# A change to a kernel

A Trainium2 kernel in Tile for eight cores. Each change is traced through the code before it is run; then its result is given, and at the end why.

## The inputs

From the reference program:

~~~python
kernel_name = 'mk_flamingo_gated_d2_seqx_r4_d0dbe0'
~~~

The reference program's inputs, by name, type and shape, before any split over the cores:

~~~text
x: bfloat16 [4, 512, 512]
ctx_512: bfloat16 [4, 512, 128]
g_xattn: bfloat16 [2]
g_ffn: bfloat16 [2]
L0_ffn_w_gate: bfloat16 [512, 8]
L0_ffn_w_gate_up: bfloat16 [8, 512, 512]
L0_ffn_w_down: bfloat16 [8, 256, 512]
L0_ffn_w_sh_gate_up: bfloat16 [512, 2048]
L0_ffn_w_sh_down: bfloat16 [1024, 512]
L1_ffn_gate_w: bfloat16 [512, 32]
L1_ffn_wg: bfloat16 [32, 512, 192]
L1_ffn_wu: bfloat16 [32, 512, 192]
L1_ffn_wd: bfloat16 [32, 192, 512]
L1_ffn_sg: bfloat16 [512, 384]
L1_ffn_su: bfloat16 [512, 384]
L1_ffn_sd: bfloat16 [384, 512]
~~~

## The kernel

This version passes the check below.

~~~python
from concourse import mybir
import concourse.bass as bass
from concourse.masks import make_identity
ACT = mybir.ActivationFunctionType
ALU = mybir.AluOpType
AX = mybir.AxisListType
BF = mybir.dt.bfloat16
F32 = mybir.dt.float32
HF = mybir.dt.float16
T = 128
NP = 2
NS = 12
def input_shard_spec():
    return {
        "x": (("core_a", "core_b"), "hbm", None),
        "ctx_512": (("core_a", "core_b"), None, None),
    }
def kernel(tc, ins, outs):
    nc = tc.nc
    mm = nc.tensor.matmul
    from contextlib import ExitStack
    with ExitStack() as es:
        wp = es.enter_context(tc.sbuf_pool(name="wp", bufs=1))
        cp = es.enter_context(tc.sbuf_pool(name="cp", bufs=1))
        kp = es.enter_context(tc.sbuf_pool(name="kp", bufs=2))
        ps = es.enter_context(tc.psum_pool(name="ps", bufs=1))
        es2 = ExitStack()
        ps2 = es2.enter_context(tc.psum_pool(name="ps2", bufs=1))
        x = ins["x"].rearrange("b s f -> (b s) f")
        ctx = ins["ctx_512"].rearrange("b s f -> (b s) f")
        ctxs = cp.tile([128, 4, 128], BF, name="ctxs")
        nc.sync.dma_start(out=ctxs[:], in_=ctx.rearrange("(k p) f -> p k f", p=128))
        xin = cp.tile([128, NP, 512], BF, name="xin", tag="xin")
        nc.scalar.dma_start(out=xin[:], in_=x.rearrange("(t p) f -> p t f", p=128))
        gat = cp.tile([128, 4], BF, name="gat")
        nc.scalar.dma_start(out=gat[:, 0:2], in_=ins["g_xattn"][:].partition_broadcast(128))
        nc.scalar.dma_start(out=gat[:, 2:4], in_=ins["g_ffn"][:].partition_broadcast(128))
        wr0 = cp.tile([128, 4, 8], BF, name="wr0")
        nc.scalar.dma_start(out=wr0[:], in_=ins["L0_ffn_w_gate"].rearrange("(p k) e -> p k e", k=4))
        wr1 = cp.tile([128, 4, 32], BF, name="wr1")
        nc.scalar.dma_start(out=wr1[:], in_=ins["L1_ffn_gate_w"].rearrange("(p k) e -> p k e", k=4))
        slots = []
        for e in range(8):
            w = wp.tile([128, 4608], BF, name=f"L0_{e}", tag=f"P{NS - 8 + e}")
            slots.append(w)
        gu0 = [w[:, 0:2048].rearrange("p (k f) -> p k f", k=4) for w in slots]
        wd0 = [w[:, 2048:3072].rearrange("p (j f) -> p j f", j=2) for w in slots]
        sgu = [[slots[2 * k + h][:, 3072:4096] for h in range(2)] for k in range(4)]
        sd0 = [w[:, 4096:4608] for w in slots]
        shg = ins["L0_ffn_w_sh_gate_up"].rearrange("(p k) f -> p k f", k=4)
        for e in range(8):
            nc.sync.dma_start(out=slots[e][:, 3072:4096], in_=shg[:, e // 2, 1024 * (e % 2):1024 * (e % 2) + 1024])
        for e in range(8):
            nc.sync.dma_start(out=sd0[e], in_=ins["L0_ffn_w_sh_down"][128 * e:128 * e + 128, :])
        for e in range(8):
            nc.sync.dma_start(out=gu0[e], in_=ins["L0_ffn_w_gate_up"][e].rearrange("(p k) f -> p k f", k=4))
            nc.sync.dma_start(out=wd0[e], in_=ins["L0_ffn_w_down"][e].rearrange("(j p) h -> p j h", p=128))
        sg1 = wp.tile([128, 4, 384], BF, name="sg1")
        su1 = wp.tile([128, 4, 384], BF, name="su1")
        sd1 = wp.tile([128, 3, 512], BF, name="sd1")
        nc.sync.dma_start(out=sg1[:], in_=ins["L1_ffn_sg"].rearrange("(p k) f -> p k f", k=4))
        nc.sync.dma_start(out=su1[:], in_=ins["L1_ffn_su"].rearrange("(p k) f -> p k f", k=4))
        nc.sync.dma_start(out=sd1[:], in_=ins["L1_ffn_sd"].rearrange("(j p) h -> p j h", p=128))
        wg1, wu1, wd1 = [], [], []
        for q in range(16):
            w = wp.tile([128, 4608], BF, name=f"L1_{q}", tag=f"P{q % NS}")
            g = w[:, 0:1536].rearrange("p (z k f) -> p z k f", z=2, k=4)
            u = w[:, 1536:3072].rearrange("p (z k f) -> p z k f", z=2, k=4)
            d = w[:, 3072:4608].rearrange("p (j h) -> p j h", j=3)
            wg1.append(g)
            wu1.append(u)
            wd1.append(d)
            for z in range(2):
                nc.sync.dma_start(out=g[:, z], in_=ins["L1_ffn_wg"][2 * q + z].rearrange("(p k) f -> p k f", k=4))
                nc.sync.dma_start(out=u[:, z], in_=ins["L1_ffn_wu"][2 * q + z].rearrange("(p k) f -> p k f", k=4))
                nc.sync.dma_start(out=d[64 * z:64 * z + 64], in_=ins["L1_ffn_wd"][2 * q + z].rearrange("(j p) h -> p j h", p=64))
        idb = cp.tile([128, 128], BF, name="idb")
        make_identity(nc, idb[:])
        idh = cp.tile([128, 128], HF, name="idh")
        nc.vector.tensor_copy(idh[:], idb[:])
        idf = cp.tile([128, 128], F32, name="idf")
        nc.vector.tensor_copy(idf[:], idb[:])
        wr0f = cp.tile([128, 4, 8], F32, name="wr0f")
        nc.vector.tensor_copy(wr0f[:], wr0[:])
        wr1f = cp.tile([128, 4, 32], F32, name="wr1f")
        nc.vector.tensor_copy(wr1f[:], wr1[:])
        mhalf = cp.tile([128, 1], F32, name="mhalf")
        nc.gpsimd.memset(mhalf[:], -0.5)
        msk = cp.tile([128, 8], F32, name="msk")
        nc.gpsimd.memset(msk[:], 1.0)
        nc.gpsimd.affine_select(msk[:], msk[:], pattern=[[-16, 8]], compare_op=ALU.is_ge, fill=0.0, base=0, channel_multiplier=1)
        nc.gpsimd.affine_select(msk[:], msk[:], pattern=[[16, 8]], compare_op=ALU.is_ge, fill=0.0, base=15, channel_multiplier=-1)
        tg = cp.tile([128, 4], F32, name="tg")
        nc.scalar.activation(tg[:], gat[:], ACT.Tanh)
        kn = ps2.tile([128, 4, 128], BF, name="kn", tag="g", bufs=3)
        for k in range(4):
            nc.tensor.transpose(kn[:, k, :], ctxs[:, k, :], idb[:])
        kT = kp.tile([128, 512], BF, name="kT", tag="a", bufs=3)
        nc.vector.tensor_copy(kT[:], kn[:].rearrange("p k f -> p (k f)"))
        KT = cp.tile([128, 8, 512], BF, name="KT")
        for v in range(8):
            nc.vector.tensor_scalar(KT[:, v, :], kT[:], msk[:, v:v + 1], None, op0=ALU.mult)
        V = cp.tile([128, 4, 8, 32], BF, name="V")
        nc.gpsimd.memset(V[:], 1.0)
        nc.vector.tensor_copy(V[:, :, :, 0:16], ctxs[:].rearrange("p k (v d) -> p k v d", v=8))
        flags = {}
        cbs0 = {}
        owner = [None]
        spawned = []
        def until(f):
            while f not in flags:
                yield 0, 0.3
        joint = []
        pvd = ps.tile([128, 512], F32, name="pvd", tag="pv", bufs=1)
        nc.vector.memset(pvd[:], 0.0)
        x32 = []
        stt = {}
        for t in range(NP):
            xt = cp.tile([128, 512], F32, name=f"x32_{t}")
            nc.vector.tensor_copy(xt[:], xin[:, t, :])
            x32.append(xt)
        def stats(t, lo=0, hi=4):
            if lo == 0:
                stt[t] = kp.tile([128, 4, 6], F32, name="st", tag=f"st{t}")
            for c in range(lo, hi):
                nc.vector.bn_stats(stt[t][:, c, :], x32[t][:, 128 * c:128 * c + 128])
        def layernorm(t, dt=HF):
            mv = kp.tile([128, 2], F32, name="mv")
            nc.vector.bn_aggr(mv[:], stt[t][:])
            ve = kp.tile([128, 1], F32, name="ve")
            nc.vector.tensor_scalar_add(ve[:], mv[:, 1:2], 1e-5)
            rs = kp.tile([128, 1], F32, name="rs")
            nc.gpsimd.tensor_tensor(rs[:], ve[:], mhalf[:], op=ALU.pow)
            yield 0, 1.3, 1
            xn = kp.tile([128, 512], HF, name="xn") if dt == HF else cp.tile([128, 512], F32, name="xnf", tag="xin")
            xo, xi = xn[:], x32[t][:]
            if dt == HF:
                xo = xn[:].rearrange("p (g v d) -> p v g d", g=4, v=8)
                xi = xi.rearrange("p (v g d) -> p v g d", g=4, v=8)
            nc.vector.tensor_scalar(xo, xi, mv[:, 0:1], rs[:], op0=ALU.subtract, op1=ALU.mult)
            yield 0, 0.8, 1
            return xn
        def transposed32(xn, dst):
            pt = ps2.tile([128, 4, 128], F32, name="ptf", tag="S", bufs=3)
            for c in range(4):
                nc.tensor.transpose(pt[:, c, :], xn[:, c::4], idf[:])
            xf = kp.tile([128, 4, 128], F32, name="xf", bufs=1)
            nc.vector.tensor_copy(xf[:], pt[:])
            nc.scalar.copy(dst, pt[:])
            return xf
        def transposed(xn, strided):
            pt = ps2.tile([128, 4, 128], HF, name="pt", tag="S", bufs=3)
            for c in range(4):
                src = xn[:, c::4] if strided else xn[:, 128 * c:128 * c + 128]
                nc.tensor.transpose(pt[:, c, :], src, idh[:])
            xT = kp.tile([128, 4, 128], HF, name="xT")
            nc.vector.tensor_copy(xT[:], pt[:])
            return xT
        def attention(L, t, go=None, done=None):
            xn = yield from layernorm(t)
            qT = transposed(xn, False)
            yield 0.3, 0.5
            while go is not None and go not in flags:
                yield 0, 0.3
            pend = []
            def pv_step(p):
                v, kt, e, pv = p
                for g in range(4):
                    mm(pv[:, 4 * (v % 2) + g, 0:17], e[:, g, :], V[:, kt, v, 0:17],
                       start=(v % 2 == 0 and kt == 0 and g == 0),
                       stop=(v % 2 == 1 and kt == 3 and g == 3), skip_group_check=True)
                if kt == 3 and v % 2 == 1:
                    c = v // 2
                    rec = kp.tile([128, 8], F32, name="rec")
                    nc.vector.reciprocal(rec[:], pv[:, :, 16])
                    tmp = kp.tile([128, 8, 16], F32, name="tmp")
                    nc.vector.scalar_tensor_tensor(tmp[:], pv[:, :, 0:16], tg[:, L:L + 1],
                                                   rec[:].unsqueeze(2).broadcast_to([128, 8, 16]), op0=ALU.mult, op1=ALU.mult)
                    xs = x32[t][:, 128 * c:128 * c + 128]
                    nc.vector.tensor_tensor(xs, xs, tmp[:].rearrange("p h d -> p (h d)"), op=ALU.add)
                    stats(t, c, c + 1)
            for v in range(8):
                pv = pvd[:, 256 * (v // 2 % 2):256 * (v // 2 % 2) + 256].rearrange("p (h d) -> p h d", h=8)
                for kt in range(4):
                    S = ps2.tile([128, 4, T], F32, name="S", tag="S", bufs=3)
                    mm(S[:].rearrange("p g t -> p (g t)"), KT[:, v, kt * 128:kt * 128 + 128],
                       qT[:].rearrange("p g t -> p (g t)"), start=True, stop=True)
                    e = kp.tile([128, 4, T], BF, name="e", tag="e", bufs=5)
                    nc.scalar.activation(e[:], S[:], ACT.Exp, scale=0.25)
                    if owner[0] is None:
                        owner[0] = (L, t)
                    if len(pend) >= 2 and owner[0] == (L, t):
                        pv_step(pend.pop(0))
                    pend.append((v, kt, e, pv))
                    yield 0.37, 0.3 * (kt % 2), 1
            if done:
                flags[done] = 1
            yield 0, 0.6, 1
            while owner[0] not in (None, (L, t)):
                yield 0, 0.2, 1
            for p in pend:
                pv_step(p)
            owner[0] = None
            yield 0.3, 1.6, 1
        def router0(t, xT):
            lg = ps2.tile([128, 8], F32, name="lg", tag="S", bufs=3)
            for k in range(4):
                mm(lg[:], xT[:, k, :], wr0f[:, k, :], start=(k == 0), stop=(k == 3))
            l = kp.tile([128, 8], F32, name="l")
            nc.scalar.copy(l[:], lg[:])
            yield 0.4, 1.0, 1
            m8 = kp.tile([128, 8], F32, name="m8")
            nc.vector.max(m8[:], l[:])
            nm = kp.tile([128, 1], F32, name="nm")
            nc.vector.tensor_scalar_mul(nm[:], m8[:, 0:1], -1.0)
            ex = kp.tile([128, 8], F32, name="ex")
            nc.scalar.activation(ex[:], l[:], ACT.Exp, bias=nm[:])
            yield 0, 1.5, 1
            em = kp.tile([128, 8], F32, name="em")
            sm = kp.tile([128, 1], F32, name="sm")
            nc.vector.scalar_tensor_tensor(em[:], l[:], m8[:, 1:2], ex[:], op0=ALU.is_ge, op1=ALU.mult, accum_out=sm[:])
            rr = kp.tile([128, 1], F32, name="rr")
            nc.vector.reciprocal(rr[:], sm[:])
            cb = kp.tile([128, 8], F32, name="cb")
            nc.vector.tensor_scalar_mul(cb[:], em[:], rr[:])
            for h in range(2):
                cx = kp.tile([128, 4, 128], HF, name="cx", tag="cx", bufs=1)
                nc.vector.tensor_copy(cx[:], cb[:, 4 * h:4 * h + 4].unsqueeze(2).broadcast_to([128, 4, 128]))
                yield 0, 1.3, 1
                pc = ps2.tile([128, 4, T], F32, name="pc", tag="S", bufs=3)
                for e in range(4):
                    mm(pc[:, e, :], cx[:, e, :], idh[:], start=True, stop=True)
                nc.scalar.copy(cbs0[t][:, 4 * h:4 * h + 4, :], pc[:])
                yield 0.27, 0.4, 1
            flags[f"cb{t}"] = 1
        def router1(t, xT):
            lg = ps2.tile([128, 32], F32, name="lg", tag="S", bufs=3)
            for k in range(4):
                mm(lg[:], xT[:, k, :], wr1f[:, k, :], start=(k == 0), stop=(k == 3))
            l = kp.tile([128, 32], F32, name="l1")
            nc.scalar.copy(l[:], lg[:])
            th = kp.tile([128, 32], F32, name="th1")
            nc.scalar.activation(th[:], lg[:], ACT.Tanh, scale=0.5)
            yield 0.4, 1.0, 1
            m8 = kp.tile([128, 8], F32, name="m8")
            nc.vector.max(m8[:], l[:])
            nc.vector.tensor_scalar(th[:], th[:], 0.5, 0.5, op0=ALU.mult, op1=ALU.add)
            em = kp.tile([128, 32], F32, name="em1")
            sm = kp.tile([128, 1], F32, name="sm")
            nc.vector.scalar_tensor_tensor(em[:], l[:], m8[:, 5:6], th[:], op0=ALU.is_ge, op1=ALU.mult, accum_out=sm[:])
            nc.vector.tensor_scalar_add(sm[:], sm[:], 1e-20)
            rr = kp.tile([128, 1], F32, name="rr")
            nc.vector.reciprocal(rr[:], sm[:])
            cb = kp.tile([128, 32], F32, name="cb1")
            nc.vector.tensor_scalar_mul(cb[:], em[:], rr[:])
            for h in range(4):
                cx = kp.tile([128, 8, 64], HF, name="cx1", tag="cx1", bufs=2)
                nc.vector.tensor_copy(cx[:], cb[:, 8 * h:8 * h + 8].unsqueeze(2).broadcast_to([128, 8, 64]))
                yield 0, 1.3, 1
                pc = ps2.tile([128, 4, T], F32, name="pc", tag="S", bufs=3)
                for e in range(4):
                    mm(pc[:, e, :], cx[:, 2 * e:2 * e + 2, :].rearrange("p a b -> p (a b)"), idh[:], start=True, stop=True)
                nc.scalar.copy(cbs1[:, 4 * h:4 * h + 4, t, :], pc[:])
                yield 0.27, 0.4, 1
            flags[f"cr{t}"] = 1
        def silu_mul(gu, cbs):
            n, w = gu.shape[1], gu.shape[3]
            th = kp.tile([128, n, w], F32, name="th", tag="th")
            nc.scalar.activation(th[:], gu[:, :, 0, :], ACT.Tanh, scale=0.5)
            nc.vector.scalar_tensor_tensor(th[:], th[:], 1.0, gu[:, :, 0, :], op0=ALU.add, op1=ALU.mult)
            a = kp.tile([128, n, w], HF, name="a", tag="a", bufs=3)
            nc.vector.scalar_tensor_tensor(a[:], th[:], 0.5, gu[:, :, 1, :], op0=ALU.mult, op1=ALU.mult)
            if cbs is not None:
                nc.vector.tensor_tensor(a[:], a[:], cbs, op=ALU.mult)
            return a
        def pipeline(units):
            gus, acts = {}, {}
            N = len(units)
            for n in range(N + 2):
                first = True
                if n < N:
                    gen = units[n][0]()
                    while True:
                        try:
                            y = next(gen)
                        except StopIteration as ex:
                            gus[n] = ex.value
                            break
                        if first and 1 <= n and y[0] > 0:
                            acts[n - 1] = silu_mul(gus.pop(n - 1), units[n - 1][1])
                            first = False
                        yield y
                elif n == N:
                    acts[n - 1] = silu_mul(gus.pop(n - 1), units[n - 1][1])
                if n >= 2:
                    yield from units[n - 2][2](acts.pop(n - 2))
        def ffn0(t, go=None):
            xn = yield from layernorm(t, F32)
            xT = kp.tile([128, 4, 128], HF, name="xT")
            xf = transposed32(xn, xT[:])
            yield 1.1, 0.7, 1
            cbs0[t] = cbs = kp.tile([128, 8, T], HF, name="cbs", bufs=2)
            spawned.append(router0(t, xf))
            if go:
                yield from until(go)
            def shared(grp):
                def gu_fn():
                    gu = ps2.tile([128, 2, 2, T], F32, name="gu", tag="g", bufs=3)
                    for m in range(2):
                        for z in range(2):
                            for k in range(4):
                                lw = sgu[k][z][:, (2 * grp + m) * 128:(2 * grp + m) * 128 + 128]
                                mm(gu[:, m, z, :], lw, xT[:, k, :], start=(k == 0), stop=(k == 3))
                        yield 0.53, 0
                    return gu
                def down(a):
                    for m in range(2):
                        mm(acc[:], a[:, m, :], sd0[2 * grp + m], start=(grp == 0 and m == 0), stop=False)
                    yield 0.53, 0
                return gu_fn, None, down
            def routed(e):
                def gu_fn():
                    yield from until(f"cb{t}")
                    gu = ps2.tile([128, 2, 2, T], F32, name="gu", tag="g", bufs=3)
                    for m in range(2):
                        for z in range(2):
                            for k in range(4):
                                lw = gu0[e][:, k, 256 * z + m * 128:256 * z + m * 128 + 128]
                                mm(gu[:, m, z, :], lw, xT[:, k, :], start=(k == 0), stop=(k == 3))
                        yield 0.53, 0
                    return gu
                def down(a):
                    for m in range(2):
                        mm(acc[:], a[:, m, :], wd0[e][:, m, :], start=False, stop=(e == 7 and m == 1))
                    yield 0.53, 0
                return gu_fn, cbs[:, e, :].unsqueeze(1).broadcast_to([128, 2, T]), down
            acc = ps.tile([128, 512], F32, name="acc", tag="acc", bufs=1)
            yield from pipeline([shared(g) for g in range(4)] + [routed(e) for e in range(8)])
            nc.vector.scalar_tensor_tensor(x32[t][:], acc[:], tg[:, 2:3], x32[t][:], op0=ALU.mult, op1=ALU.add)
            stats(t)
            yield 0, 2.4, 1
        xT2 = kp.tile([128, 4, 2, T], HF, name="xT2", bufs=1)
        cbs1 = cp.tile([128, 16, 2, T], HF, name="cbs1")
        accs = {}
        accn = {0: 0, 1: 0}
        def f1_group(q, js, ts):
            w = len(ts) * T
            xs = [xT2[:, k, ts[0]:ts[-1] + 1] for k in range(4)]
            def gu_fn():
                if q is not None:
                    for t in ts:
                        yield from until(f"cr{t}")
                if joint:
                    gu = joint[0].tile([128, 3, 2, 256], F32, name="gu", tag="G", bufs=2)
                else:
                    gu = ps2.tile([128, 2, 2, T], F32, name="gu", tag="g", bufs=3)
                gu = gu[:, 0:len(js), :, 0:w]
                for n, j in enumerate(js):
                    for z in range(2):
                        for k in range(4):
                            if q is None:
                                mm(gu[:, n, z, :], (sg1, su1)[z][:, k, 128 * j:128 * j + 128], xs[k], start=(k == 0), stop=(k == 3))
                            else:
                                for hf in range(2):
                                    mm(gu[64 * hf:64 * hf + 64, n, z, :], (wg1, wu1)[z][q][:, hf, k, 64 * j:64 * j + 64], xs[k],
                                       start=(k == 0), stop=(k == 3))
                    yield 0.53 * len(ts), 0
                return gu
            def down(a):
                for n, j in enumerate(js):
                    wd = sd1[:, j, :] if q is None else wd1[q][:, j, :]
                    for m, t in enumerate(ts):
                        if t not in accs:
                            accs[t] = ps.tile([128, 512], F32, name=f"acc{t}", tag="acc" if t == 0 else "pv", bufs=1)
                        accn[t] += 1
                        mm(accs[t][:], a[:, n, m * T:m * T + T], wd, start=(accn[t] == 1), stop=(accn[t] == 51))
                    if accn[ts[0]] == 51 and ts == [0]:
                        fin(0)
                yield 0.27 * len(ts) * len(js), 0
            cb = None
            if q is not None:
                cb = cbs1[:, q, ts[0]:ts[-1] + 1].rearrange("p t f -> p (t f)").unsqueeze(1).broadcast_to([128, len(js), w])
            return gu_fn, cb, down
        def ffn1_pre(t):
            xn = yield from layernorm(t, F32)
            xf = transposed32(xn, xT2[:, :, t, :])
            yield 1.1, 0.7, 1
            spawned.append(router1(t, xf))
        def fin(t):
            nc.vector.scalar_tensor_tensor(res[t][:], accs[t][:], tg[:, 3:4], x32[t][:], op0=ALU.mult, op1=ALU.add)
        def chain0():
            yield from attention(0, 0, None, "a00")
            yield from ffn0(0)
            flags["f00"] = 1
            yield from attention(1, 0, "a01", "a10")
            yield from ffn1_pre(0)
            yield from until("f01")
            yield from pipeline([f1_group(q, js, [0]) for q in [None] + list(range(QA)) for js in ([0, 1], [2])])
            flags["g0"] = 1
        def chain1():
            yield from attention(0, 1, "a00", "a01")
            yield from ffn0(1, "f00")
            flags["f01"] = 1
            yield from attention(1, 1, "a10")
            yield from ffn1_pre(1)
            yield from until("cr1")
            yield from until("g0")
            es2.close()
            joint.append(es.enter_context(tc.psum_pool(name="ps3", bufs=1)))
            yield from pipeline([f1_group(q, [0, 1, 2], [1]) for q in [None] + list(range(QA))]
                                + [f1_group(q, [0, 1, 2], [0, 1]) for q in range(QA, NS)]
                                + [f1_group(q, [0, 1, 2], [0]) for q in range(NS, 16)]
                                + [f1_group(q, [0, 1, 2], [1]) for q in range(NS, 16)])
        def sched(gens):
            now = 0.0
            st = [[0.0, 0, g] for g in gens]
            while st or spawned:
                while spawned:
                    st.append([now, 1, spawned.pop()])
                ok = [c for c in st if c[0] <= now + 0.1]
                if not ok:
                    now = min(c[0] for c in st)
                    continue
                c = max(ok, key=lambda c: (c[1], -c[0]))
                y = next(c[2], None)
                if y is None:
                    st.remove(c)
                    continue
                now += y[0]
                c[0] = now + y[1]
                c[1] = y[2] if len(y) > 2 else 0
        QA = 6
        res = [cp.tile([128, 512], BF, name=f"res{t}") for t in range(NP)]
        with tc.manual_schedule(engines={mybir.EngineType.PE, mybir.EngineType.Activation, mybir.EngineType.DVE}):
            for t in range(NP):
                stats(t)
            sched([chain0(), chain1()])
            fin(1)
        ev = [cp.tile([128, 8, 512], BF, name=f"every{t}") for t in range(NP)]
        o = outs[0].rearrange("b s f -> (b s) f").rearrange("(r t p) f -> t p r f", r=8, t=NP)
        with tc.collective(replica_groups=[list(range(8))], shared_outs=[ev[0][:], ev[1][:]], sems=NP) as cc:
            for t in range(NP):
                cc.remote_dma_broadcast_einops(ev[t][:], res[t][:], remote_sem=cc.sems[t], repeat="R p f -> S p R f")
            for t in range(NP):
                cc.wait_inc(cc.sems[t], 16, acquire=[ev[t][:]])
        for t in range(NP):
            for h in range(4):
                eng = nc.sync if h % 2 == 0 else nc.scalar
                eng.dma_start(out=o[t, :, 2 * h:2 * h + 2], in_=ev[t][:, 2 * h:2 * h + 2])
~~~

## The check

Each version is built for the chip and then run in the instruction-level simulator with its race detector on. The run must end, and the outputs must be finite and agree with the reference within bounds. A version can fail by a data race, a semaphore race, a deadlock, NaN or inf, wrong values, a read of memory that it has not written, or a refusal by the build. The simulator fills memory that was never written with NaN and refuses most reads of bytes that still belong to an earlier tile. Tile gives a tile its slot at its first write; tiles of one tag take their slots in the order in which the code first writes them, while other ready work may be reordered; a deadlock over slots is found when the kernel is built.

## Change 1, to the kernel above

~~~diff
--- before.py
+++ after.py
@@ -103,6 +103,23 @@
         V = cp.tile([128, 4, 8, 32], BF, name="V")
         nc.gpsimd.memset(V[:], 1.0)
         nc.vector.tensor_copy(V[:, :, :, 0:16], ctxs[:].rearrange("p k (v d) -> p k v d", v=8))
+        sq = kp.tile([128, 512], F32, name="sq", tag="xf", bufs=1)
+        cf = ctxs[:].rearrange("p k f -> p (k f)")
+        nc.vector.tensor_tensor(sq[:], cf, cf, op=ALU.mult)
+        nk = kp.tile([128, 32], F32, name="nk")
+        nc.vector.reduce_sum(nk[:], sq[:].rearrange("p (v d) -> p v d", d=16), axis=AX.X)
+        nm1 = kp.tile([128, 1], F32, name="nm1")
+        nc.vector.reduce_max(nm1[:], nk[:], axis=AX.X)
+        big = kp.tile([128, 1], BF, name="big")
+        nc.vector.tensor_scalar(big[:], nm1[:], 200.0, None, op0=ALU.is_gt)
+        ones = kp.tile([128, 1], BF, name="ones")
+        nc.vector.memset(ones[:], 1.0)
+        nbig = ps2.tile([1, 1], F32, name="nbig", tag="S", bufs=3)
+        mm(nbig[:], big[:], ones[:], start=True, stop=True)
+        nbi = cp.tile([1, 1], mybir.dt.int32, name="nbi")
+        nc.vector.tensor_copy(nbi[:], nbig[:])
+        ET = mybir.EngineType
+        unsafe = nc.values_load(nbi[0:1, 0:1], engines=(ET.PE, ET.Activation, ET.DVE), min_val=0, max_val=128)
         flags = {}
         cbs0 = {}
         owner = [None]
@@ -116,14 +133,15 @@
         x32 = []
         stt = {}
         for t in range(NP):
-            xt = cp.tile([128, 512], F32, name=f"x32_{t}")
+            xt = kp.tile([128, 512], F32, name=f"x32_{t}", tag=f"x32_{t}")
             nc.vector.tensor_copy(xt[:], xin[:, t, :])
             x32.append(xt)
-        def stats(t, lo=0, hi=4):
+        def stats(t, lo=0, hi=4, x=None):
+            x = x32[t] if x is None else x
             if lo == 0:
                 stt[t] = kp.tile([128, 4, 6], F32, name="st", tag=f"st{t}")
             for c in range(lo, hi):
-                nc.vector.bn_stats(stt[t][:, c, :], x32[t][:, 128 * c:128 * c + 128])
+                nc.vector.bn_stats(stt[t][:, c, :], x[:, 128 * c:128 * c + 128])
         def layernorm(t, dt=HF):
             mv = kp.tile([128, 2], F32, name="mv")
             nc.vector.bn_aggr(mv[:], stt[t][:])
@@ -144,7 +162,7 @@
             pt = ps2.tile([128, 4, 128], F32, name="ptf", tag="S", bufs=3)
             for c in range(4):
                 nc.tensor.transpose(pt[:, c, :], xn[:, c::4], idf[:])
-            xf = kp.tile([128, 4, 128], F32, name="xf", bufs=1)
+            xf = kp.tile([128, 4, 128], F32, name="xf", tag="xf", bufs=1)
             nc.vector.tensor_copy(xf[:], pt[:])
             nc.scalar.copy(dst, pt[:])
             return xf
@@ -156,6 +174,31 @@
             xT = kp.tile([128, 4, 128], HF, name="xT")
             nc.vector.tensor_copy(xT[:], pt[:])
             return xT
+        def safe_attention(L, t, qT, xnew):
+            for v in range(8):
+                for g in range(4):
+                    h = 16 * (4 * v + g)
+                    S = ps2.tile([128, 512], F32, name="S", tag="S", bufs=3)
+                    mm(S[:], qT[:, g, :], KT[:, v, :], start=True, stop=True)
+                    mx = kp.tile([128, 1], F32, name="mx")
+                    nc.vector.reduce_max(mx[:], S[:], axis=AX.X)
+                    nc.vector.tensor_scalar_mul(mx[:], mx[:], -0.25)
+                    e = kp.tile([128, 4, 128], BF, name="e", tag="e", bufs=5)
+                    nc.scalar.activation(e[:].rearrange("p k f -> p (k f)"), S[:], ACT.Exp, scale=0.25, bias=mx[:])
+                    pt = ps2.tile([128, 4, 128], BF, name="S", tag="S", bufs=3)
+                    for k in range(4):
+                        nc.tensor.transpose(pt[:, k, :], e[:, k, :], idb[:])
+                    eT = kp.tile([128, 4, 128], BF, name="e", tag="e", bufs=5)
+                    nc.vector.tensor_copy(eT[:], pt[:])
+                    o = ps2.tile([128, 32], F32, name="S", tag="S", bufs=3)
+                    for k in range(4):
+                        mm(o[:, 0:17], eT[:, k, :], V[:, k, v, 0:17], start=(k == 0), stop=(k == 3))
+                    rec = kp.tile([128, 1], F32, name="recs")
+                    nc.vector.reciprocal(rec[:], o[:, 16:17])
+                    nc.vector.tensor_tensor(rec[:], rec[:], tg[:, L:L + 1], op=ALU.mult)
+                    nc.vector.scalar_tensor_tensor(xnew[:, h:h + 16], o[:, 0:16], rec[:], x32[t][:, h:h + 16], op0=ALU.mult, op1=ALU.add)
+            for c in range(4):
+                nc.vector.bn_stats(stt[t][:, c, :], xnew[:, 128 * c:128 * c + 128])
         def attention(L, t, go=None, done=None):
             xn = yield from layernorm(t)
             qT = transposed(xn, False)
@@ -163,6 +206,7 @@
             while go is not None and go not in flags:
                 yield 0, 0.3
             pend = []
+            xnew = kp.tile([128, 512], F32, name=f"x32_{t}", tag=f"x32_{t}")
             def pv_step(p):
                 v, kt, e, pv = p
                 for g in range(4):
@@ -176,9 +220,9 @@
                     tmp = kp.tile([128, 8, 16], F32, name="tmp")
                     nc.vector.scalar_tensor_tensor(tmp[:], pv[:, :, 0:16], tg[:, L:L + 1],
                                                    rec[:].unsqueeze(2).broadcast_to([128, 8, 16]), op0=ALU.mult, op1=ALU.mult)
-                    xs = x32[t][:, 128 * c:128 * c + 128]
-                    nc.vector.tensor_tensor(xs, xs, tmp[:].rearrange("p h d -> p (h d)"), op=ALU.add)
-                    stats(t, c, c + 1)
+                    xs = slice(128 * c, 128 * c + 128)
+                    nc.vector.tensor_tensor(xnew[:, xs], x32[t][:, xs], tmp[:].rearrange("p h d -> p (h d)"), op=ALU.add)
+                    stats(t, c, c + 1, xnew)
             for v in range(8):
                 pv = pvd[:, 256 * (v // 2 % 2):256 * (v // 2 % 2) + 256].rearrange("p (h d) -> p h d", h=8)
                 for kt in range(4):
@@ -201,6 +245,9 @@
             for p in pend:
                 pv_step(p)
             owner[0] = None
+            with tc.If(unsafe != 0):
+                safe_attention(L, t, qT, xnew)
+            x32[t] = xnew
             yield 0.3, 1.6, 1
         def router0(t, xT):
             lg = ps2.tile([128, 8], F32, name="lg", tag="S", bufs=3)
~~~

### Trace

1. Hunks in order.
 - Setup: `sq` (tag `xf`, one buffer), `nk`, `nm1`, `big`, `ones`, a PSUM tile `nbig` (tag `S`), an int32 tile `nbi`, and `values_load` on PE, Activation and DVE.
 - `xt` moves from `cp` to `kp`, tag `x32_{t}`, two slots; `stats` gains `x`.
 - `xf` gets an explicit tag `xf`.
 - New `safe_attention`, on tags `S`, `e`, `mx`, `recs`.
 - `attention` allocates `xnew`; `pv_step` writes it instead of updating `x32[t]` in place.
 - After the last `pv_step` a `tc.If(unsafe != 0)` may rewrite `xnew` and `stt[t]`; then `x32[t] = xnew`.

2. Are the setup operands legal? `sq` is [128, 512] F32, 2048 bytes, the same as `xf` [128, 4, 128] F32. `nk` reduces 32 groups of 16 on the free axis, `nm1` reduces 32 to 1. `mm(nbig[:], big[:], ones[:], start=True, stop=True)` has K=128, M=1, N=1, BF operands and an F32 output in PSUM. Entries of `big` are 0 or 1, so the count is an integer from 0 to 128, inside `min_val=0, max_val=128`. VectorE copies it from PSUM to the SBUF tile `nbi`, int32. Everything is written before it is read, and `nbi` is never written again.

3. Does `sq` on the one-slot tag `xf` block the later `xf`? Its last reader is the `nk` reduction, before either chain starts. The slot is free by the first `transposed32`.

4. Two slots for `x32_t`: is a third tile needed at any time? Trip L=0: `xt` has one slot and `xnew` takes the other at the `pv_step` of v=1, kt=3. `x32[t]` still names `xt` in all four column steps and in the If, then is rebound. `ffn0` updates the new tile in place. Trip L=1: the next `xnew` is first written long after the last read of `xt`, which lies in the L=0 If. The final `fin` reads `x32[t]`, the L=1 tile. At most two are live.

5. Is every byte of `xnew` written when the branch is not taken? `c = v // 2` takes 0, 1, 2, 3 for v = 1, 3, 5, 7, each writing 128 columns: 512 in all. `stats(t, c, c + 1, xnew)` makes a new `stt[t]` at c=0 and fills the four records. So the normal path gives the values of the earlier in-place add.

6. Does `safe_attention` compute the same thing? `xn` is laid out (g v d), so chunk g of `qT` holds features (v d) and `KT[:, v, :]` is masked to rows 16v..16v+15. `S` is [128 tokens, 512 keys], one 2 KiB bank. The head lies at `h = 16 * (4 * v + g)`: v=0, g=0 gives 0; v=3, g=2 gives 224; v=7, g=3 gives 496, and 496+16 = 512. This matches the view `(v g d)`. Bias is -0.25 times the row maximum, with scale 0.25, so the exponent is at most 0. Four BF transposes fill `pt` (1024 bytes, BF in and out as the Trainium skill's PSUM page requires of a transpose). `o[:, 16]` sums the ones column of `V`. `o*rec + x32` follows. Each VectorE instruction takes only one PSUM tensor: `o[:, 0:16]` with SBUF `x32`. Both paths agree while the exponent of the normal path, which has no row maximum taken off, stays in range; for the inputs of the check, with which the kernel before the change passes, the threshold 200 need not be known.

7. Matmul dtypes: `qT` HF against `KT` BF is the pair in the `S` product outside the branch with operands swapped; both are 2-byte, N=512 fits one bank.

8. PSUM slots of tag `S`, three: does some outer tile stay held while the If runs? Attention's `S` is read by Exp before its yield; `lg`, `pc`, `pt`, `ptf` are each evacuated before the following yield. So none is held across a switch of chains. Inside, `S`, `pt`, `o` are consumed in turn. `pvd` is not touched in the branch, so another chain's accumulation bits survive.

9. Slots of tag `e`, five: can the other chain hold some over the If? Yes. After `flags[done] = 1`, chain 0 yields 0.6 while chain 1 may start. At T chain 1 issues kt=0 (clock +0.37), then kt=1 (+0.37 = 0.74); chain 0 is then eligible and has the earlier time. So about two `e` tiles of chain 1, three with slack, sit in its `pend` with readers after the If. Chain 0 drains its own `pend` before `owner[0] = None`. Two or three slots remain. One trip of the branch holds `e` and `eT`; `e` is done after the four transposes, `eT` after the `o` products. Two live tiles fit if slots come from a free pool, which is how the allocator is described; a strict rotation would reach chain 1's slot and lock. The described allocator closes it.

10. Does the If stop the weight DMAs? Tiles `L1_q` for q ≥ 4 are written in the code before the chains, yet they wait for slots that are released after the first If. The branch contains only PE, Activation and DVE work, exactly the engines of `values_load` and of `manual_schedule`; SP has no instruction inside. An If is one scheduling unit, which need not make earlier SP work finish first. The builder's handling is not printed, so a residual doubt stays.

11. Cross-engine order in the branch: `pv_step` writes `xnew` on DVE, the branch rewrites it on DVE; `stt[t]` likewise. Tile draws these dependencies, and GpSimd's later `pow` depends on them through `ve`.

12. Space: `wp` is 12·9216 + 9216 = 119808 bytes. `cp` without `x32` is about 41980. `kp` was about 34100 and gains 8192 for `x32` and under 1 KiB of small tiles. The sum is near 204.5 thousand bytes against about 212992 usable; over 7 KiB remains.

13. Weighing: no fault is certain. The riskiest new accesses are the `e` tiles inside the If while the other chain's `pend` holds slots; the five buffers and `for p in pend: pv_step(p)` before the branch close it. A slot deadlock or a refusal of the If inside the manual schedule would be the alternatives. The forecast is a pass.

Verdict before the run: it passes the check (chance of passing: 70 in 100).

### Result

The version deadlocked.

~~~text
concourse.bass_interp.DeadlockException: Deadlock detected!
Tile e_693 (needed by I-687, BassTileConditionalBlock from kernel.py::248) is waiting for a slot of tag 'e' (without tag= or offset=, a tile's tag is its name) of pool 'kp' (bufs=5); only 2 of that tag's slots are held (by e_667, e_671), but this control-flow block can't start until as many are free as its body uses.
Tile L1_4_194 (needed by I-195, InstDMACopy from kernel.py::74) is waiting for a slot of tag 'P4' of pool 'wp' (bufs=1); all of that tag's slots are held by L0_0_120.
Tile L1_5_201 (needed by I-202, InstDMACopy from kernel.py::74) is waiting for a slot of tag 'P5' of pool 'wp' (bufs=1); all of that tag's slots are held by L0_1_121.
Tile L1_6_208 (needed by I-209, InstDMACopy from kernel.py::74) is waiting for a slot of tag 'P6' of pool 'wp' (bufs=1); all of that tag's slots are held by L0_2_122.
Tile L1_7_215 (needed by I-216, InstDMACopy from kernel.py::74) is waiting for a slot of tag 'P7' of pool 'wp' (bufs=1); all of that tag's slots are held by L0_3_123.
Tile L1_8_222 (needed by I-223, InstDMACopy from kernel.py::74) is waiting for a slot of tag 'P8' of pool 'wp' (bufs=1); all of that tag's slots are held by L0_4_124.
Tile L1_9_229 (needed by I-230, InstDMACopy from kernel.py::74) is waiting for a slot of tag 'P9' of pool 'wp' (bufs=1); all of that tag's slots are held by L0_5_125.
Tile L1_10_236 (needed by I-237, InstDMACopy from kernel.py::74) is waiting for a slot of tag 'P10' of pool 'wp' (bufs=1); all of that tag's slots are held by L0_6_126.
Tile L1_11_243 (needed by I-244, InstDMACopy from kernel.py::74) is waiting for a slot of tag 'P11' of pool 'wp' (bufs=1); all of that tag's slots are held by L0_7_127.
If the tiles on a line above must be live at the same time, raise bufs= for their tag or give some of them another tag.
[cut]
~~~

## Trying a fix

The message says that the conditional block, which needs `e_693`, waits for tag `e`: `e_667` and `e_671` hold 2 of 5 slots, and the block cannot start until as many are free as its body uses. So the body likely counts for more than the 3 left, since its `e` and `eT` tiles may run ahead over all of `bufs=5`. The holders are likely the other chain's `pend`: it keeps two tiles once `owner[0]` is another trip's, and their `pv_step` matmuls follow the If in PE order. Neither side can move. The `L0_*` slots of the `P4` to `P11` lines wait behind it; the rest is cut. `safe_attention` on the shared tag set this off. A repair must give the body slots that no outer tile holds; a larger `bufs=` would also let the body count more.

~~~diff
--- before.py
+++ after.py
@@ -184,10 +184,10 @@
                     nc.vector.reduce_max(mx[:], S[:], axis=AX.X)
                     nc.vector.tensor_scalar_mul(mx[:], mx[:], -0.25)
-                    e = kp.tile([128, 4, 128], BF, name="e", tag="e", bufs=5)
+                    e = kp.tile([128, 4, 128], BF, name="es", tag="es", bufs=2)
                     nc.scalar.activation(e[:].rearrange("p k f -> p (k f)"), S[:], ACT.Exp, scale=0.25, bias=mx[:])
                     pt = ps2.tile([128, 4, 128], BF, name="S", tag="S", bufs=3)
                     for k in range(4):
                         nc.tensor.transpose(pt[:, k, :], e[:, k, :], idb[:])
-                    eT = kp.tile([128, 4, 128], BF, name="e", tag="e", bufs=5)
+                    eT = kp.tile([128, 4, 128], BF, name="es", tag="es", bufs=2)
                     nc.vector.tensor_copy(eT[:], pt[:])
                     o = ps2.tile([128, 32], F32, name="S", tag="S", bufs=3)
~~~

Tag `es` is used only in the body, so both its slots are free when each If starts; `e` and `eT` alternate on them and each is released by the PE work of its own trip. The cost is 2048 bytes, giving about 207500 of about 212800. The body may also claim all three `S` slots, but every outer `S` tile has its reader before the yield. A fault hidden behind the cut message, or in the branch itself, remains the main risk. Chance of passing: 82 in 100.

The patched version passed the check.

The pass confirms that slots outside tag `e` free the block; it does not show what the body counted on `e` or which chain held the two slots, and the patched version was not run on a chip. One phrase is false: "it keeps two tiles" should read that `pend` keeps every tile issued while `owner[0]` is another trip's. The figure "about 207500" does not follow from step 12 either: its sum of near 204.5 thousand bytes plus 2048 is about 206500, and the space suffices with both figures. The patch cures the fault for 2048 bytes; tag `S` is still shared.

## Why change 1 failed

The rule comes from the message: a control-flow block "can't start until as many are free as its body uses". It bears on tag `e` because the body of `with tc.If(unsafe != 0):` drew from it while tiles whose readers stand after the block still held slots.

In the kernel before the change the same overlap of the two chains was harmless: no block asked for `e` slots together, so each `e` tile took a slot when one came free.

On a chip. The build stops while the instructions are being ordered, so no program exists and nothing reaches a chip.

The trace in hindsight. Step 9 went wrong. It found tiles of the other chain held over the If, and two or three slots left, then closed with "Two live tiles fit if slots come from a free pool". That assumed slots are taken and returned one by one inside the If. The block needs its whole demand free before it starts, and a body of 32 trips with two `e` tiles each, under `bufs=5`, may use more slots than the two live in one trip.

Step 10 stated that "An If is one scheduling unit" but applied it only to DMAs. Step 13 leaned on `for p in pend: pv_step(p)`, which drains only the finishing chain's tiles; its alternative, a slot deadlock, was the actual result. Step 8's "consumed in turn" leaves the same gap for tag `S`. The patched version still draws `S`, `pt` and `o` from it in the block and passes, as the outer `S` tiles have their readers before the yield.

To carry over. When the body of a control-flow block allocates from a tag that code outside the block also uses, compare the slots the whole body uses with those free at its entry, counting as taken every outer tile whose readers come after the block; the peak of live tiles in one trip of the body is not the measure.
